# A change to a kernel

A Trainium2 kernel in raw Bass. Each change is traced through the code before it is run; then its result is given, and at the end why.

## The inputs

From the reference program:

~~~python
kernel_name = 'mk_gnn_ffn_d2_gnn_r8_1fa3ff'
~~~

The reference program's inputs, by name, type and shape:

~~~text
x: float32 [3750, 512]
src: int32 [60000]
dst: int32 [60000]
edge_type_8: int32 [60000]
edge_weight: float32 [60000]
L0_gnn_Wfc: float32 [8, 64, 512]
L0_gnn_Wa: float32 [8, 128]
L0_gnn_w1: float32 [256, 512]
L0_gnn_b1: float32 [256]
L0_gnn_w2: float32 [512, 256]
L0_gnn_b2: float32 [512]
L0_gnn_ln_g: float32 [512]
L0_gnn_ln_b: float32 [512]
L0_ffn_gate_weight: float32 [512, 16]
L0_ffn_w1: float32 [16, 512, 512]
L0_ffn_b1: float32 [16, 512]
L0_ffn_w2: float32 [16, 512, 512]
L0_ffn_b2: float32 [16, 512]
L1_gnn_W: float32 [512, 512]
L1_gnn_a_src: float32 [8, 64]
L1_gnn_a_dst: float32 [8, 64]
L1_gnn_et_emb: float32 [8, 8]
L1_gnn_ln_gamma: float32 [512]
L1_gnn_ln_beta: float32 [512]
L1_ffn_Wr: float32 [8, 512]
L1_ffn_br: float32 [8]
L1_ffn_W1: float32 [8, 512, 256]
L1_ffn_b1: float32 [8, 256]
L1_ffn_W2: float32 [8, 256, 512]
L1_ffn_b2: float32 [8, 512]
~~~

## The kernel

This version passes the check below. Parts that the changes do not touch are left out, as marked.

~~~python
from contextlib import ExitStack
import concourse.bass as bass
from concourse import mybir
F32 = mybir.dt.float32
BF16 = mybir.dt.bfloat16
I32 = mybir.dt.int32
ALU = mybir.AluOpType
ACT = mybir.ActivationFunctionType
AX = mybir.AxisListType.X
P = 128
N = 3750
D = 512
KC = D // P
NT = -(-N // P)
NPAD = NT * P
H, DH = 8, 64
E = 60000
CH = 16
GE = 256
J = GE // P
GC = 15
CL = GC * GE
EPAD = CH * CL
NG = EPAD // GE
NGR = -(-E // GE)
SB = 2 * GE
TBLK = 5
HD = D // 2
GS = GC - 2 * TBLK
SBT = 6
LEAD = 4
DR = 5
PICKS = CH * TBLK
PICKS_BEFORE = (3, 0)
TURNS_AT = ({**{22 + 3 * n: ("d", n) for n in range(GC - 1)}, 72: ("d", GC - 1), **{m: ("g", i) for i, m in enumerate((4, 9, 14, 38, 54))}},
            {**{4 + 4 * n: ("d", n) for n in range(GC - 1)}, 78: ("d", GC - 1), **{m: ("g", i) for i, m in enumerate((2, 7, 21, 37, 53))}})
OH = 4
HT = NT // 2
STEPS = NGR + NT - 1
# ... lines 40 to 48 stand in the diff
AHEAD = 3
PAD_DST = NPAD - 1
EPS = 1e-5
BIG = 1.0e30
TB = 3
NB = NT // TB
BT = TB * P
DFF0 = 256
E0 = 16
CAP = N // E0 * 2
Q0 = 4
# ... lines 60 to 63 left out
CB = 6
NEVER = 9999.0
assert TBLK * 2 + GS == GC and all(len(a) == GC + GS for a in TURNS_AT) and HT * H <= P and HT * 2 == NT
assert NT % TB == 0 and MT % TB == 0 and NT % CB == 0 and OS <= MS < HEAD and J == 2 and PQ * Q0 == CAP and NG >= NGR and P * CH * GC * J == EPAD
class Chain:
    def __init__(self, eng, sem):
        self.eng, self.sem, self.base, self.k, self.i, self.per = eng, sem, 0, 0, None, 0
# ... lines 71 to 82 left out
def wait_here(eng, sem, value, passed):
    eng.wait_ge(sem, value)
    eng.sem_inc(passed, 1)
def bcast_last(ap, n):
    return ap.unsqueeze(len(ap.shape)).to_broadcast([*ap.shape, n])
class Core:
    pass
def setup(k):
    nc = k.nc
    with ExitStack() as ctx:
        sem = lambda n: nc.alloc_semaphore(name="setup_" + n)
# ... lines 94 to 102 left out
        with nc.Block() as block:
            @block.gpsimd
            def _(pool):
                chain = Chain(pool, pool_chain)
                g = nc.gpsimd
                iota = lambda out, pattern, base=0, up=0: g.iota(out, pattern=pattern, base=base, channel_multiplier=up, allow_small_or_imprecise_dtypes=True)
                g.iota(gate_i[:, :], pattern=[[0, 1]], base=0, channel_multiplier=1)
                iota(k.steps[:, :], [[1, STEPS]])
                iota(k.node[:, :], [[P, NT]], up=1)
                iota(q7[:, :], [[0, CH], [1, H]])
                iota(spread_at[:, :], [[1, HT * H + P]], base=-HT * H)
                g.memset(one_i[:, :], 1)
                chain(g.iota(shifts[:, :], pattern=[[-1, 30]], base=29, channel_multiplier=0))
                pool.sem_inc(consts_ready, 1)
# ... lines 117 to 124 left out
            def _(dve):
# ... lines 126 to 128 left out
                v.memset(k.zero_bf[:, :], 0.0)
                dve.wait_ge(consts_ready, 1)
                v.tensor_single_scalar(pmod_i[:, 0:1], gate_i[:, :], H - 1, ALU.bitwise_and)
                chain(v.tensor_single_scalar(pmod_i[:, 1:2], gate_i[:, :], 3, ALU.logical_shift_right))
                v.tensor_copy(k.iota_bf[:, :], k.iota)
                v.tensor_copy(k.pid[:, :], gate_i[:, :])
                v.tensor_copy(k.lanes[:, 0:1], gate_i[:, :])
                v.tensor_scalar(k.lanes[:, 1:2], k.node[:, 0:1], float(P), None, ALU.add)
                v.tensor_tensor(k.bits[:, :], one_i[:, :], shifts[:, :], ALU.logical_shift_left)
                v.tensor_scalar(k.valid[:, :], k.node[:, :], float(N), None, ALU.is_lt)
                chain(v.tensor_copy(pmod[:, :], pmod_i[:, :]))
                v.tensor_scalar(k.spread[:, :], spread_at[:, :], pmod[:, 0:1], None, ALU.is_equal)
                v.tensor_copy(k.kind[:, :], pmod[:, 0:1])
                v.tensor_copy(k.half_tile[:, 0:1], pmod[:, 1:2])
                v.tensor_scalar(k.half_tile[:, 1:2], pmod[:, 1:2], float(HT), None, ALU.add)
                v.tensor_scalar(k.head_sel[:, :], k.iota[:, 0:H], pmod[:, 0:1], None, ALU.is_equal)
                v.tensor_scalar(k.head_sel_t[:, :], q7[0:H, :], k.pid[0:H, 0:1], None, ALU.is_equal)
                v.tensor_scalar(k.chunk_sel[:, 1:CH + 1], k.iota[:, 0:CH], pmod[:, 1:2], None, ALU.is_equal)
def normalise(k, out, t):
    return k.nc.vector.tensor_scalar(out, k.x[:, t, :], k.mv[:, t, 0:1], k.rstd[:, bass.ds(t, 1)], ALU.subtract, ALU.mult)
def front(k, name, layer, I, w_dram, a_src_dram, a_dst_dram):
    nc = k.nc
    slope = 0.01 if layer == 0 else 0.2
    with ExitStack() as ctx:
        sem = lambda n: nc.alloc_semaphore(name=name + n)
# ... lines 154 to 157 left out
        spread_out = k.alpha
        wide = sb("wide", [P, CL + 2], F32)
# ... lines 160 to 170 left out
        ck, cmp, freed, steps_f = (k.alpha[:, n * STEPS:(n + 1) * STEPS] for n in range(4))
        steps_i = k.alpha[:, 4 * STEPS:6 * STEPS].bitcast(I32).rearrange("p (a n) -> p a n", a=2)
        kt, kg, g256 = k.alpha[:, 6 * STEPS:6 * STEPS + NT], k.alpha[:, 6 * STEPS + NT:6 * STEPS + 2 * NT], k.alpha[:, 7 * STEPS:8 * STEPS]
        S = TBLK * SB
# ... lines 175 to 182 left out
        hn_t = lambda c, at: (k.alpha[:, at] if c == KC - 1 else edge[:, c, at])
# ... lines 184 to 235 left out
        with nc.Block() as block:
            @block.sync
            def _(sp):
                def load_x(b):
                    rows = I["x"] if layer == 0 else k.x_rows
                    last = NT // SBT - 1
                    full = SBT - 1 if layer == 0 and b == last else SBT
                    sp.dma_start(k.x[:, b * SBT:b * SBT + full, :],
                                 rows[b * SBT * P:(b * SBT + full) * P, :].rearrange("(t p) d -> p t d", p=P)).then_inc(x_loaded[b], 16)
                    if layer == 0 and b == last:
# ... lines 246 to 262 left out
                for c in range(CH):
                    rows = slice(c * H, (c + 1) * H)
                    if layer == 0:
                        sp.dma_start(wide[rows, :].bitcast(I32), I["dst_list"][c * CL:(c + 1) * CL + 2].partition_broadcast(H)).then_inc(wide_loaded, 16)
                    else:
                        sp.dma_start(wide[rows, 0:CL], I["weight_list"][c * CL:(c + 1) * CL].partition_broadcast(H)).then_inc(wide_loaded, 16)
# ... lines 269 to 305 left out
            def _(pool):
                def pick(i):
                    for j in range(J):
                        for c in range(CH):
# ... lines 310 to 313 left out
                            pool.indirect_dma_start(picked[:, at:at + H], None, k.src_scores[:, :],
                                                    bass.IndirectOffsetOnAxis(k.src_chunks[:, n:n + 1], 0)).then_inc(gathered[i * J + j], 16)
# ... lines 316 to 328 left out
                for n in range(NT):
                    if n % 8 == 4:
                        pool.wait_ge(scattered, 16 * n)
                    pool.indirect_dma_start(k.first_scores[:, :], bass.IndirectOffsetOnAxis(k.first_edge[:, n:n + 1], 0),
# ... lines 333 to 338 left out
            def _(dve):
# ... lines 340 to 385 left out
                dst = wide[:, :].bitcast(I32)
                def make_bounds(step):
                    if step == 0:
                        dve.wait_ge(wide_loaded, 16 * CH)
                        chain(v.tensor_tensor(bounds[:, PREV, :], dst[:, 0:CL], dst[:, 1:CL + 1], ALU.is_equal))
                    elif step == 1:
                        chain(v.tensor_tensor(bounds[:, NEXT, :], dst[:, 2:CL + 2], dst[:, 1:CL + 1], ALU.is_equal))
# ... lines 393 to 398 left out
                def count_ends(t):
                    chain(v.tensor_scalar(cmp[:, 0:NGR - 1], g256[:, 0:NGR - 1], incl[:, t:t + 1], 0.0, ALU.is_lt, ALU.add, accum_out=kt[:, t:t + 1]))
                def count_steps(t):
                    v.scalar_tensor_tensor(freed[0:1, 0:NGR], k.steps[0:1, 0:NGR], kg[0:1, t:t + 1], freed[0:1, 0:NGR], ALU.is_ge, ALU.add)
                    chain(v.scalar_tensor_tensor(ck, k.steps[:, :], kt[:, t:t + 1], ck, ALU.is_gt, ALU.add))
                if layer == 0:
# ... lines 405 to 407 left out
                    v.tensor_scalar(upper, src_i, float(HT * P), None, ALU.is_ge)
                    chain(v.tensor_single_scalar(part_i[:, 1, :], src_i, 7, ALU.logical_shift_right))
                    v.scalar_tensor_tensor(split[:, 0, :], upper, float(P), part_i[:, 0, :], ALU.mult, ALU.add)
                    chain(v.scalar_tensor_tensor(split[:, 1, :], upper, -float(HT), part_i[:, 1, :], ALU.mult, ALU.add))
                    dve.sem_inc(parts_ready, 1)
                    v.tensor_single_scalar(part_i[:, 0, :], dst_i, P - 1, ALU.bitwise_and)
                    chain(v.tensor_single_scalar(part_i[:, 1, :], dst_i, 7, ALU.logical_shift_right))
                    chain(v.tensor_copy(lo_hi, part_i))
                    lanes = k.ps[7][:, 0:P]
                    chain(v.tensor_copy(lanes, k.iota))
                    for b in range(NOH):
# ... lines 419 to 421 left out
                        v.tensor_tensor(oh_lo[:, b % 2], bcast_last(lo_hi[:, 0, at], P), lanes.unsqueeze(1).to_broadcast([P, TO, P]), ALU.is_equal)
                        v.tensor_tensor(oh_hi[:, b % 2], bcast_last(lo_hi[:, 1, at], NT), lanes[:, 0:NT].unsqueeze(1).to_broadcast([P, TO, NT]),
                                        ALU.is_equal).then_inc(onehots_made, 1)
                    dve.wait_ge(onehots_used, NOH)
                    chain(v.tensor_copy(hist, k.ps[5][:, 0:NT]))
                    dve.sem_inc(hist_ready, 1)
                    v.tensor_scalar(empty, hist, 0.0, None, ALU.is_equal)
                    v.tensor_scalar(dump, k.node[:, :], float(EPAD), None, ALU.add)
# ... lines 430 to 438 left out
                    dve.sem_inc(first_ready, 1)
                else:
                    dve.wait_ge(kinds_loaded, 16 * CH + 16)
                    v.tensor_tensor(by_kind[:, :, :], et[:, :].unsqueeze(1).to_broadcast([P, CH, H]), bcast_last(k.chunk_sel[:, 1:CH + 1], H), ALU.mult)
                    chain(v.tensor_scalar(e[:, :], e[:, :].bitcast(I32), k.kind[:, 0:1], None, ALU.is_equal))
                    dve.sem_inc(kinds_ready, 1)
                    dve.wait_ge(wide_loaded, 16 * CH)
                    for m in range(MP):
                        at = piece(m)
                        dve.wait_ge(kinds_spread, m + 1)
                        v.scalar_tensor_tensor(wide[:, at], k.ps[5 + m % 2][:, 0:at.stop - at.start], 1.0, wide[:, at], ALU.add, ALU.mult).then_inc(mod_read, 1)
# ... lines 450 to 452 left out
                if layer == 0:
                    v.memset(ck, 0.0)
                    v.tensor_scalar(freed, k.steps[:, :], 3.0, None, ALU.add)
                    chain(v.tensor_scalar(g256, k.steps[:, :], float(GE), float(GE), ALU.mult, ALU.add))
                for m in range(PICKS + 1):
# ... lines 458 to 466 left out
                    if m < PICKS:
# ... lines 468 to 472 left out
                        for half in range(2):
                            ins = v.tensor_scalar(onehot[:, m % OH, half, :], row_slots[c % 2][:, 0, b * SB:(b + 1) * SB], k.lanes[:, half:half + 1], None, ALU.is_equal)
                        ins.then_inc(onehot_ready, 1)
                    if m >= 1:
                        c, b, u = (m - 1) // TBLK, (m - 1) % TBLK, (m - 1) % 2
                        if b == 0:
                            dve.wait_ge(tiles_loaded[c % 2], c // 2 * 16 + 16)
                        if m >= 3:
                            dve.wait_ge(block_done, m - 2)
                        dve.wait_ge(selected, m)
                        v.scalar_tensor_tensor(masked[0:HT * H, u, :], row_slots[c % 2][0:HT * H, 1, b * SB:(b + 1) * SB], k.half_tile[0:HT * H, 0:1],
# ... lines 484 to 497 stand in the diff
                    pe.wait_ge(hn_ready, n + 1)
                    if n >= 2:
                        pe.wait_ge(hn_t_ready, n - 1)
                    for c in range(KC):
                        mm = nc.tensor.transpose(k.ps[n % 2][:, c * P:(c + 1) * P], hn[:, n % 2, c * P:(c + 1) * P], k.ident[:, :])
                    mm.then_inc(hn_turned, 1)
                def score(g):
                    tiles = group_tiles(g)
                    pe.wait_ge(hn_t_ready, tiles[-1] + 1)
                    if g >= 2:
                        pe.wait_ge(s_taken, g - 1)
# ... lines 509 to 577 left out
                for m in range(PICKS + 1):
                    if m < PICKS:
# ... lines 580 to 582 left out
                        for part in range(3):
                            for half in range(2):
                                mm = nc.tensor.matmul(k.ps[5 + m % 2][0:HT * H, :], parts[:, part, half, :], onehot[:, m % OH, half, :],
                                                      start=(part == 0 and half == 0), stop=(part == 2 and half == 1))
# ... lines 587 to 596 left out
            def _(act):
# ... lines 598 to 604 left out
                def take_scores(g):
# ... lines 606 to 611 left out
                    nc.scalar.copy(s_t[:, g % 2, 0:w_], k.ps[2 + g % 2][0:2 * H, 0:w_]).then_inc(s_taken, 1)
                root(0)
                root(1)
                for n in range(NT):
# ... lines 616 to 620 left out
                    nc.scalar.copy(edge[:, :, at], turned_x[:, 0:KC - 1, :])
                    nc.scalar.copy(k.alpha[:, at], turned_x[:, KC - 1, :]).then_inc(hn_t_ready, 1)
# ... lines 623 to 626 left out
                for n in range(NT):
# ... lines 628 to 632 left out
                    nc.scalar.copy(z[:, n % 2, :], k.ps[3 + n % 2][:, :]).then_inc(z_copied, 1)
# ... lines 634 to 638 left out
                for m, (kind, n) in enumerate(turn_order):
# ... lines 640 to 645 left out
                    nc.scalar.copy(out, k.ps[0][:, 0:GE]).then_inc(turn_copied, 1)
                    if kind == "d" and n + DR < GC:
                        load_dst(n + DR)
                for b in range(TBLK):
                    act.wait_ge(block_done, (CH - 1) * TBLK + b + 1)
                    nc.scalar.copy(e[:, b * SB:(b + 1) * SB], sums[b])
# ... lines 652 to 654 left out
        av = k.alpha[:, :].rearrange("p (c g j h) -> p c g j h", c=CH, g=GC, j=J)
        TURNS = GC * J
        TR = PT
        with nc.Block() as block:
# ... lines 659 to 662 left out
            def _(dve):
# ... lines 664 to 696 left out
                if layer == 1:
                    chain(v.tensor_tensor(e[:, :], e[:, :], wide[:, 0:CL], ALU.mult))
# ... lines 699 to 733 left out
def aggregate(k, name, layer):
    nc = k.nc
    with ExitStack() as ctx:
        sem = lambda n: nc.alloc_semaphore(name=name + n)
        sb = lambda n, s, d: ctx.enter_context(nc.sbuf_tensor(name + n, s, d))
        zg = sb("zg", [P, SLOTS, J, D], F32)
        msg = sb("msg", [P, MS, J * 2, HW], F32)
        onehot = sb("onehot", [P, OS - 1, J, P], F32)
        spare = [a[:, :, :].rearrange("p t h -> p (t h)")[:, 0:P] for a in (k.s_src, k.s_dst)]
        lanes_of = lambda m, j: onehot[:, m, j, :] if m < OS - 1 else spare[j]
        prepared, msg_ready, summed, evicted, cleared, chain_sem = (
# ... lines 745 to 771 stand in the diff
                for n in range(STEPS):
                    evict(n)
# ... lines 774 to 780 stand in the diff
                for g in range(NGR):
                    r = g % SLOTS
                    if g >= SLOTS:
                        pool.wait_ge(slot_free, g - SLOTS + 1)
                    for j in range(J):
                        n = g * J + j
                        if n >= IN_FLIGHT:
                            f, i = divmod(n - IN_FLIGHT, J)
                            pool.wait_ge(gathered[f % SLOTS][i], (f // SLOTS + 1) * 16)
                        pool.indirect_dma_start(zg[:, r, j, :], None, k.z_rows[:, :],
                                                bass.IndirectOffsetOnAxis(k.src_groups[:, n:n + 1], 0)).then_inc(gathered[r][j], 16)
            @block.sync
            def _(sp):
                def free(n):
                    steps = sp.value_load(k.group_freed[0:1, n:n + 1], min_val=3, max_val=STEPS + 2)
                    sp.wait_ge(msg_ready, steps)
                    sp.sem_inc(slot_free, 1)
                for g in range(NGR):
                    for j in range(J):
                        sp.wait_ge(gathered[g % SLOTS][j], (g // SLOTS + 1) * 16)
                    sp.sem_inc(group_ready, 1)
                    if AHEAD <= g < AHEAD + NGR - SLOTS:
                        free(g - AHEAD)
# ... lines 804 to 824 stand in the diff
                inv = k.den_inv[:, :].rearrange("p (u h) -> p u h", h=H // 2)
                if layer == 0:
                    chain(v.tensor_scalar(inv, den, 1e-30, None, ALU.max))
                else:
                    chain(v.tensor_scalar(inv, den, 1e-10, None, ALU.add))
# ... lines 830 to 839 stand in the diff
                pe.sem_inc(summed, HEAD)
# ... lines 841 to 854 stand in the diff
    return a.rearrange("p t (a n) -> p (t a) n", a=2)
def tile_moments(k, chain, mv, stat, src):
    v = k.nc.vector
    for j in range(TB):
        ins = v.bn_stats(stat[:, j, :], src[:, j, :])
    chain(ins)
    for j in range(TB):
        ins = v.bn_aggr(mv[:, j, :], stat[:, j, :])
    return ins
def add_branch(k, dve, chain, n, res, mv, std, std_ready, gain, offset):
    v = k.nc.vector
# ... lines 866 to 885 left out
def renorm(k, act, n, xn, shift, x_ready, xn_ready):
    act.wait_ge(x_ready, n + 1)
    for j in range(TB):
        t = n * TB + j
        ins = k.nc.scalar.activation(xn[:, j, :], k.x[:, t, :], ACT.Identity, bias=shift[:, t:t + 1], scale=k.rstd[:, t:t + 1])
    ins.then_inc(xn_ready, 1)
def finish_layer0(k, I):
    nc = k.nc
    name = "fin0_"
    with ExitStack() as ctx:
        sem = lambda n: nc.alloc_semaphore(name=name + n)
# ... lines 897 to 907 left out
        room = k.alpha[:, :]
# ... lines 909 to 922 left out
        with nc.Block() as block:
# ... lines 924 to 940 left out
            def _(dve):
                v = nc.vector
                chain = Chain(dve, chain_sem)
                def divide(n):
                    a = node_sums(k, n * TB, TB).rearrange("p u (h d) -> p u h d", d=DH)
                    inv = k.den_inv[:, n * (TB * H):(n + 1) * (TB * H)].rearrange("p (u h) -> p u h", h=H // 2)
                    v.tensor_tensor(a, a, bcast_last(inv, DH), ALU.mult).then_inc(g_ready, 1)
# ... lines 948 to 953 left out
                def receive(n):
                    a = node_sums(k, n * TB, TB)
                    dve.wait_ge(y_turned, n * TB + TB)
                    chain(v.tensor_tensor(res.rearrange("p t (a n) -> p t a n", a=2), a.rearrange("p (t a) n -> p t a n", a=2),
                                          rowp[:, 0, :].rearrange("p (a n) -> p a n", a=2).unsqueeze(1).to_broadcast([P, TB, 2, HD]), ALU.add))
# ... lines 959 to 984 left out
            def _(act):
                chain = Chain(act, act_chain)
                def norm(n):
                    for j in range(TB):
                        t = n * TB + j
                        ins = nc.scalar.activation(hn[:, n % 2, j, :], k.x[:, t, :], ACT.Identity, bias=shift1[:, t:t + 1], scale=k.rstd[:, t:t + 1])
                    ins.then_inc(hn_ready, 1)
                def expo(n):
                    act.wait_ge(g_ready, n + 1)
                    chain(nc.scalar.activation(halves(ex[:, :, :]), node_sums(k, n * TB, TB), ACT.Relu, scale=-1.0))
                    nc.scalar.activation(ex[:, :, :], ex[:, :, :], ACT.Exp, scale=-1.0).then_inc(ex_ready, 1)
                def take(turned, n, out, at):
                    for j in range(TB):
                        act.wait_ge(turned, n * TB + (j + 1))
                        nc.scalar.copy(out[:, :, j * P:(j + 1) * P], k.ps[(at + j) % 2][:, :].rearrange("p (c n) -> p c n", c=KC)).then_inc(turn_copied, 1)
# ... lines 1000 to 1100 left out
def finish_layer1(k, I):
    nc = k.nc
    name = "fin1_"
    with ExitStack() as ctx:
        sem = lambda n: nc.alloc_semaphore(name=name + n)
# ... lines 1106 to 1110 left out
        x_t = k.alpha[:, 0:KC * BT].rearrange("p (c n) -> p c n", c=KC)
        zeros = k.alpha[:, KC * BT:KC * BT + D]
# ... lines 1113 to 1122 left out
        with nc.Block() as block:
# ... lines 1124 to 1139 left out
            def _(dve):
# ... lines 1141 to 1143 left out
                dve.sem_inc(shift_ready, 1)
                for n in range(NB):
                    a = node_sums(k, n * TB, TB)
                    heads = a.rearrange("p u (h d) -> p u h d", d=DH)
                    inv = k.den_inv[:, n * (TB * H):(n + 1) * (TB * H)].rearrange("p (u h) -> p u h", h=H // 2)
                    chain(v.tensor_tensor(heads, heads, bcast_last(inv, DH), ALU.mult))
# ... lines 1150 to 1162 left out
            def _(act):
                def norm(n):
                    for j in range(TB):
                        t = n * TB + j
                        ins = nc.scalar.activation(hn[:, n % 2, j, :], k.x[:, t, :], ACT.Identity, bias=shift[:, t:t + 1], scale=k.rstd[:, t:t + 1])
                    ins.then_inc(hn_ready, 1)
                def take(n):
                    if n > 0:
                        act.wait_ge(scored, n)
                    for j in range(TB):
                        act.wait_ge(x_turned, n * TB + (j + 1))
                        nc.scalar.copy(x_t[:, :, j * P:(j + 1) * P], k.ps[j][:, :].rearrange("p (c n) -> p c n", c=KC)).then_inc(turn_copied, 1)
# ... lines 1175 to 1210 left out
def choose_tokens(k, I):
    nc = k.nc
    name = "choose_"
    with ExitStack() as ctx:
        sem = lambda n: nc.alloc_semaphore(name=name + n)
# ... lines 1216 to 1238 left out
        with nc.Block() as block:
# ... lines 1240 to 1248 left out
            def _(dve):
# ... lines 1250 to 1254 left out
                v.tensor_tensor(logits[:, :, :], logits[:, :, :], bcast_last(red[:, :], E0), ALU.subtract).then_inc(to_act, 1)
# ... lines 1256 to 1262 left out
                chain(v.tensor_tensor(by_expert, logits[:, :, :], bcast_last(red[:, :], E0), ALU.mult))
                chain(v.tensor_tensor(by_expert, by_expert, bcast_last(k.valid[:, :], E0), ALU.mult))
                chain(v.tensor_tensor(by_expert, by_expert, bcast_last(vm1[:, :], E0), ALU.add))
# ... lines 1266 to 1270 left out
                with dve.Fori(0, 15) as b:
                    chain.enter(b, per)
                    bits = step_bits[:, bass.ds(b, 1), :].rearrange("p a d -> p (a d)")
                    low = step_bits[:, bass.ds(b, 1), 0:1].rearrange("p a d -> p (a d)").to_broadcast([P, E0])
                    chain(v.tensor_tensor(cand[:, :, :], thr[:, :].unsqueeze(1).to_broadcast([P, 3, E0]), bcast_last(bits, E0), ALU.bitwise_or))
                    chain(v.tensor_tensor(at_least[:, :, :, :], aff[:, :, :].unsqueeze(1).to_broadcast([P, 3, E0, NT]),
                                          bcast_last(cand[:, :, :].bitcast(F32), NT), ALU.is_ge))
                    chain(v.tensor_reduce(count[:, :, :], at_least[:, :, :, :], AX, ALU.add))
                    dve.sem_inc(to_pe, 1)
                    dve.wait_ge(from_pe, b + 1)
                    chain(v.tensor_scalar(flag[:, :, :], k.ps[0][:, 0:3 * E0].rearrange("p (d e) -> p d e", d=3), float(CAP), None, ALU.is_ge))
# ... lines 1282 to 1285 left out
                level = bcast_last(thr[:, :].bitcast(F32), NT)
                v.tensor_tensor(sel[:, 0, :, :], aff[:, :, :], level, ALU.is_gt)
                chain(v.tensor_tensor(sel[:, 1, :, :], aff[:, :, :], level, ALU.is_equal))
                dve.sem_inc(to_pe, 1)
# ... lines 1290 to 1300 left out
                chain(v.tensor_tensor(incl[:, 1], incl[:, 1], bcast_last(count[:, 0, :], NT), ALU.add))
# ... lines 1302 to 1313 left out
                chain(v.tensor_scalar(tmp_q, pos[:, :, :], float(PQ), None, ALU.is_ge))
                for q in range(2, Q0):
                    chain(v.scalar_tensor_tensor(tmp_q, pos[:, :, :], float(q * PQ), tmp_q, ALU.is_ge, ALU.add))
                v.tensor_tensor(in_quarter[:, :, :, :].rearrange("p e t q -> p (e t) q"), bcast_last(flat(tmp_q), Q0),
                                k.iota[:, 0:Q0].unsqueeze(1).to_broadcast([P, W, Q0]), ALU.is_equal)
                chain(v.scalar_tensor_tensor(place[:, :, :], tmp_q, -float(PQ), pos[:, :, :], ALU.mult, ALU.add))
                v.tensor_tensor(by_quarter[:, :, :, :, :].rearrange("p e t q f -> p (e t) q f"),
                                bcast_last(in_quarter[:, :, :, :].rearrange("p e t q -> p (e t) q"), 5),
# ... lines 1322 to 1337 left out
def experts0(k, I):
# ... lines 1339 to 1342 left out
    with ExitStack() as ctx:
        sem = lambda n: nc.alloc_semaphore(name=name + n)
# ... lines 1345 to 1357 left out
            sem(n) for n in ("chain", "turned", "xg_t_ready", "h_ready", "h_done", "y_ready", "y_done"))
# ... lines 1359 to 1365 left out
        b1_col = lambda e, f: b1[:, :, :].rearrange("p e f -> p (e f)")[:, bass.ds(e * F + f, 1)]
        gate_col = lambda e, q: k.slot_gate[:, :, :].rearrange("p e q -> p (e q)")[:, bass.ds(e * Q0 + q, 1)]
        tokens = k.slot_token[:, :, :].rearrange("p e q -> p (e q)")
        gates = k.slot_gate[:, :, :].rearrange("p e q -> p (e q)")
        with nc.Block() as block:
# ... lines 1371 to 1381 left out
            def _(pool):
                def gather(n, u):
                    wait_here(pool, gather_tok_ready, n + 1, passed)
                    for q in range(Q0):
                        pool.indirect_dma_start(xg[:, u, q, :], None, k.hn_rows[:, :],
                                                bass.IndirectOffsetOnAxis(gather_tok[:, u, q:q + 1], 0)).then_inc(gathered[u], 16)
                def body(i, last):
                    for u in range(U):
                        if not last:
# ... lines 1391 to 1393 left out
                        for q in range(Q0):
                            pool.indirect_dma_start(k.x_rows[:, :], bass.IndirectOffsetOnAxis(add_tok[:, u, q:q + 1], 0),
                                                    y[:, u, q, :], None, compute_op=ALU.add).then_inc(added, 16)
                        pool.wait_ge(added, i * (U * Q0 * 16) + (u + 1) * Q0 * 16)
                        pool.sem_inc(added_all, 1)
# ... lines 1399 to 1404 left out
            def _(dve):
                v = nc.vector
                chain = Chain(dve, chain_sem)
                def place_list(n, b):
                    at = k.place[:, :, :].rearrange("p e t -> p (e t)")[:, bass.ds(n * NT, NT)]
                    v.tensor_tensor(placed[:, b], bcast_last(at, PQ), k.iota_bf[:, 0:PQ].unsqueeze(1).to_broadcast([P, NT, PQ]),
                                    ALU.is_equal).then_inc(placed_ready, 1)
                def read_list(n, b):
                    dve.wait_ge(list_copied, n + 1)
                    at = bass.ds(n * Q0, Q0)
                    v.tensor_tensor(part[:, 1, :], listed[:, b, :, 4], listed[:, b, :, 3], ALU.add)
                    chain(v.scalar_tensor_tensor(part[:, 0, :], listed[:, b, :, 1], float(P), listed[:, b, :, 0], ALU.mult, ALU.add))
                    v.tensor_tensor(gates[:, at], part[:, 1, :], listed[:, b, :, 2], ALU.add)
                    chain(v.tensor_copy(tokens[:, at], part[:, 0, :]))
                def body(i, lists, last):
                    for u in range(U):
# ... lines 1421 to 1425 left out
                        v.tensor_copy(add_tok[:, u, :], tokens[:, bass.ds(e * Q0, Q0)]).then_inc(add_tok_ready, 1)
                        dve.wait_ge(w_loaded[u], i * 48 + 48)
                        for q in range(Q0):
                            dve.wait_ge(y_ready, i * (U * Q0) + (u * Q0 + q + 1))
                            if q == 0 and not last:
                                v.tensor_copy(gather_tok[:, u, :], tokens[:, bass.ds(e * Q0 + U * Q0, Q0)]).then_inc(gather_tok_ready, 1)
# ... lines 1432 to 1435 left out
                dve.sem_inc(added_all, U)
                dve.sem_inc(y_done, U * Q0)
# ... lines 1438 to 1453 left out
            def _(act):
                def take(n):
                    for q in range(Q0):
                        act.wait_ge(turned, n * Q0 + (q + 1))
                        nc.scalar.copy(xg_t[:, :, q * PQ:(q + 1) * PQ],
                                       k.ps[q][:, 0:KC * PQ].rearrange("p (c n) -> p c n", c=KC)).then_inc(xg_t_ready, 1)
                def take_list(n, bank, b):
                    act.wait_ge(list_summed, n + 1)
                    nc.scalar.copy(listed[:, b, :, :].rearrange("p q f -> p (q f)"), k.ps[bank][0:PQ, 0:Q0 * 5]).then_inc(list_copied, 1)
                def body(i, lists, last):
                    for u in range(U):
# ... lines 1465 to 1467 left out
                        if not (last and u == U - 1):
# ... lines 1469 to 1480 left out
            def _(pe):
# ... lines 1482 to 1491 left out
                def sum_list(n, bank, b):
                    pe.wait_ge(placed_ready, n + 1)
                    for t in range(NT):
                        mm = nc.tensor.matmul(k.ps[bank][0:PQ, 0:Q0 * 5], placed[:, b, t, :],
                                              k.by_quarter[:, bass.ds(n, 1), t, :, :].rearrange("p a q f -> p (a q f)"),
                                              start=(t == 0), stop=(t == NT - 1))
                    mm.then_inc(list_summed, 1)
                def body(i, lists, last):
                    for u in range(U):
                        pe.wait_ge(w_loaded[u], i * 48 + 48)
                        pe.wait_ge(xg_t_ready, i * (U * Q0) + (u * Q0 + Q0))
                        if not last:
# ... lines 1504 to 1508 left out
                        if not (last and u == U - 1):
# ... lines 1510 to 1537 left out
def route1(k, I):
    nc = k.nc
    name = "route1_"
    with ExitStack() as ctx:
        sem = lambda n: nc.alloc_semaphore(name=name + n)
# ... lines 1543 to 1550 left out
        both = sb("both", [P, E1, NT], F32)
# ... lines 1552 to 1576 left out
        with nc.Block() as block:
# ... lines 1578 to 1586 left out
            def _(pool):
                g = nc.gpsimd
                g.iota(tile_at[:, :], pattern=[[P, MT]], base=0, channel_multiplier=0, allow_small_or_imprecise_dtypes=True)
                g.iota(dump[:, :], pattern=[[P, 2]], base=MT * P, channel_multiplier=1, allow_small_or_imprecise_dtypes=True).then_inc(consts, 1)
            @block.vector
            def _(dve):
# ... lines 1593 to 1600 left out
                v.tensor_tensor(lg[:, :, :], lg[:, :, :], bcast_last(red[:, :], E1), ALU.subtract).then_inc(to_act, 1)
# ... lines 1602 to 1604 left out
                chain(v.tensor_tensor(lg[:, :, :], lg[:, :, :], bcast_last(red[:, :], E1), ALU.mult))
# ... lines 1606 to 1616 left out
                v.tensor_tensor(k.weights[:, :, :], top[:, :, 0:2], bcast_last(red[:, :], 2), ALU.mult)
                expert = k.iota[:, 0:E1].unsqueeze(1).to_broadcast([P, NT, E1])
                for s in range(2):
                    ins = v.tensor_tensor(oh[:, s, :, :], expert, bcast_last(top_f[:, s, :], E1), ALU.is_equal)
                chain(ins)
                for s in range(2):
                    ins = v.tensor_tensor(oh[:, s, :, :], oh[:, s, :, :], bcast_last(k.valid[:, :], E1), ALU.mult)
# ... lines 1624 to 1657 left out
                dve.sem_inc(named_ready, 1)
                for b in range(PIECES):
# ... lines 1660 to 1662 left out
                    v.tensor_tensor(low[:, b % LOWS, :, :], bcast_last(slot_bf[:, 0, at], P), k.iota_bf[:, :].unsqueeze(1).to_broadcast([P, WB, P]),
                                    ALU.is_equal).then_inc(low_ready, 1)
# ... lines 1665 to 1689 left out
def experts1(k, I):
    nc = k.nc
    name = "exp1_"
    with ExitStack() as ctx:
        sem = lambda n: nc.alloc_semaphore(name=name + n)
# ... lines 1695 to 1705 left out
        R = MT // TB
        with nc.Block() as block:
            @block.sync
            def _(sp):
                rows = k.slot_out[0:MT * P].rearrange("(t p) d -> t p d", p=P)
                sp.sem_inc(y_free, TB)
                with sp.Fori(0, R) as i:
# ... lines 1713 to 1716 left out
                    sp.sem_inc(y_free, TB)
            @block.gpsimd
            def _(pool):
                for n in range(MT):
                    if n >= TB:
                        pool.wait_ge(turned, n + 1)
                    pool.indirect_dma_start(xin[:, n % TB, :], None, k.hn_rows[:, :],
                                            bass.IndirectOffsetOnAxis(k.slot_tokens[:, n:n + 1], 0)).then_inc(x_loaded[n % TB], 16)
# ... lines 1725 to 1760 left out
            def _(pe):
# ... lines 1762 to 1790 left out
                pe.sem_inc(y_done, TB)
                pe.sem_inc(x_t_ready, TB)
                pe.sem_inc(g_ready, TB)
                pe.sem_inc(turned, TB)
# ... lines 1795 to 1807 left out
def combine1(k, out):
    nc = k.nc
    name = "combine_"
    with ExitStack() as ctx:
        sem = lambda n: nc.alloc_semaphore(name=name + n)
# ... lines 1813 to 1816 left out
        chain_sem = sem("chain")
        gathered = [sem(f"gathered{j}") for j in range(CB)]
        R = NT // CB
        with nc.Block() as block:
# ... lines 1821 to 1836 left out
            def _(pool):
                with pool.Fori(0, R) as i:
                    for j in range(CB):
                        wait_here(pool, idx_ready, i * CB + (j + 1), passed)
                        for s in range(2):
                            pool.indirect_dma_start(yg[:, j, s, :], None, k.slot_out[:, :],
                                                    bass.IndirectOffsetOnAxis(idx[:, j, s:s + 1], 0)).then_inc(gathered[j], 16)
            @block.sync
            def _(sp):
                with sp.Fori(0, R - 1) as i:
                    sp.wait_ge(x_done, i * CB + CB)
                    sp.dma_start(out[0:(R - 1) * CB * P, :].rearrange("(i j p) d -> i p j d", j=CB, p=P)[i],
                                 k.x[:, bass.ds(i * CB, CB), :]).then_inc(stored, 16)
                sp.wait_ge(x_done, NT)
                last = (R - 1) * CB
                sp.dma_start(out[last * P:(NT - 1) * P, :].rearrange("(j p) d -> p j d", p=P), k.x[:, last:NT - 1, :]).then_inc(stored, 16)
                sp.dma_start(out[(NT - 1) * P:N, :], k.x[0:N - (NT - 1) * P, NT - 1, :]).then_inc(stored, 16)
                sp.wait_ge(stored, 16 * (R + 1))
def build(nc, I, out):
    k = Core()
    k.nc = nc
    with ExitStack() as ctx:
        sb = lambda n, s, d: ctx.enter_context(nc.sbuf_tensor(n, s, d))
        k.banks = ctx.enter_context(nc.psum_tensor("bank", [P, 8, 512], F32))
        k.ps = [k.banks[:, b, :] for b in range(8)]
# ... lines 1862 to 1874 left out
        k.before = sb("before", [P, P], F32)
        k.steps = sb("steps", [P, STEPS], F32)
        k.iota = k.steps[:, 0:P]
# ... lines 1878 to 1882 left out
        k.lanes = sb("lanes", [P, 2], F32)
# ... lines 1884 to 1892 left out
        k.step_group = sb("step_group", [1, STEPS + 2], I32)
        k.step_tile = sb("step_tile", [1, LATE + STEPS], I32)
        k.group_freed = sb("group_freed", [1, NGR], I32)
        k.zero_bf = sb("zero_bf", [P, P], BF16)
        k.step_base = sb("step_base", [P, STEPS], F32)
# ... lines 1898 to 1914 left out
        for layer in range(2):
            w, a_src, a_dst = (("L0_gnn_WfcT", "L0_gnn_a_src", "L0_gnn_a_dst"), ("L1_gnn_WT", "L1_gnn_a_src", "L1_gnn_a_dst"))[layer]
            with ExitStack() as gnn:
                k.alpha = gnn.enter_context(nc.sbuf_tensor(f"alpha{layer}", [P, NG * J * H], F32))
                stage(front, f"front{layer}_", layer, I, I[w], I[a_src], I[a_dst])
                k.acc_all = gnn.enter_context(nc.sbuf_tensor(f"acc{layer}", [P, (NT + 1) * 2, HW], F32))
# ... lines 1921 to 1959 left out
    I = {n: nc.dram_tensor("in_" + n, v.shape, mb.dt.from_np(v.dtype), kind="ExternalInput").ap() for n, v in arrays.items()}
# ... lines 1961 to 1964 left out
~~~

## The check

Each version is built for the chip and then run in the instruction-level simulator with its race detector on. The run must end, and the outputs must be finite and agree with the reference within bounds. A version can fail by a data race, a semaphore race, a deadlock, NaN or inf, wrong values, a read of memory that it has not written, or a refusal by the build. The simulator fills memory that was never written with NaN and refuses most reads of bytes that still belong to an earlier tile. The race detector takes semaphore waits and drains, with what follows from them, as order. Queue order serves between TensorE's matmuls and transposes, except in the row-tile case below; on another engine it does not order a compute instruction's write after an earlier compute instruction's read, whatever the distance. It also counts as data races, when nothing orders them, two engines on one PSUM bank and 32-partition quadrant, reads included; two matmuls from different row tiles of one tiling mode into one bank and quadrant; and two Pool instructions in which different Q7 cores both read or both write the same 16 partitions, the cores being counted from each operand's start partition. A wait on an engine's compute instruction covers its earlier compute instructions. Most reads of SBUF or PSUM bytes last written under another tensor's name are refused, padding included.

## Change 1, to the kernel above

~~~diff
--- before.py
+++ after.py
@@ -40,9 +40,10 @@
 HEAD = 6
 MS = 4
 OS = 3
-COEF = 3
+SCALE_BLOCK = 16
+SCALE_RING = 64
 SLOTS = 8
-IN_FLIGHT = 2
+IN_FLIGHT = 3
 LATE = 1
 HD = D // 2
 HW = HD + H // 2
@@ -484,14 +485,22 @@
                                                k.ps[5 + u][0:HT * H, :], ALU.is_equal, ALU.mult).then_inc(mask_done, 1)
                 if layer == 0:
                     v.tensor_copy(steps_i[:, 1, :], ck)
-                    v.tensor_scalar(k.step_base[:, :], ck, float(P), None, ALU.mult)
+                    chain(v.tensor_scalar(k.step_base[:, :], ck, float(P), None, ALU.mult))
+                    tile, third, last = steps_i[0:1, 1, :], steps_i[0:1, 0, :], steps_f[0:1, :]
+                    packed = k.step_tile[:, LATE:]
+                    v.tensor_scalar(packed, tile, 512.0, 272.0, ALU.mult, ALU.add)
+                    chain(v.tensor_scalar(third, tile, 43.0, None, ALU.mult))
+                    chain(v.tensor_single_scalar(third, third, 7, ALU.logical_shift_right))
+                    chain(v.scalar_tensor_tensor(third, third, -3.0, tile, ALU.mult, ALU.add))
+                    v.tensor_scalar(last, third, 2.0, None, ALU.is_equal)
+                    chain(v.scalar_tensor_tensor(packed, third, -238.0, packed, ALU.mult, ALU.add))
+                    chain(v.scalar_tensor_tensor(packed, last, 336.0, packed, ALU.mult, ALU.add))
                     chain(v.tensor_tensor(steps_f, k.steps[:, :], ck, ALU.subtract))
                     chain(v.tensor_copy(steps_i[:, 0, :], steps_f))
-                    v.memset(k.step_tile[:, 0:LATE], 0)
+                    v.memset(k.step_tile[:, 0:LATE], 272)
                     v.memset(k.step_group[:, STEPS:], 0)
                     v.tensor_copy(k.group_freed[:, :], freed[0:1, 0:NGR])
-                    v.tensor_copy(k.step_group[:, 0:STEPS], steps_i[0:1, 0, :])
-                    chain(v.tensor_copy(k.step_tile[:, LATE:], steps_i[0:1, 1, :]))
+                    chain(v.tensor_copy(k.step_group[:, 0:STEPS], steps_i[0:1, 0, :]))
             @block.tensor
             def _(pe):
                 def turn(n):
@@ -745,27 +754,24 @@
             sem("prepared"), sem("msg_ready"), sem("summed"), sem("evicted"), sem("cleared"), sem("chain"))
         group_ready, slot_free = sem("group_ready"), sem("slot_free")
         gathered = [[sem(f"gathered{r}_{j}") for j in range(J)] for r in range(SLOTS)]
-        lanes = k.ps[4][:, 0:P]
-        scale = [k.ps[5 + u][:, 0:J * H] for u in range(COEF)]
+        lanes = k.iota[:, :]
+        scales = k.banks[:, 6:8, :].rearrange("p b n -> p (b n)")
+        scales_ready = sem("scales_ready")
         zslots = zg[:, :, :, :].rearrange("p r j d -> p r (j d)")
         with nc.Block() as block:
             @block.scalar
             def _(act):
                 def evict(n):
                     act.wait_ge(evicted, n + 1)
-                    t = act.value_load(k.step_tile[0:1, bass.ds(n, 1)], min_val=0, max_val=NT - 1)
+                    x = act.value_load(k.step_tile[0:1, n:n + 1], min_val=0, max_val=(NT - 1) * 512 + 272)
                     act.wait_ge(summed, n + (HEAD - 1))
-                    nc.scalar.copy(k.acc_all[:, bass.ds(t * 2, 2), :], k.banks[:, bass.ds(((t + 1) & 1) * 2, 2), 0:HW]).then_inc(evicted, 1)
+                    nc.scalar.copy(k.acc_all[:, bass.ds((x >> 9) * 2, 2), :], k.banks[:, bass.ds((x >> 6) & 6, 2), 0:HW]).then_inc(evicted, 1)
                 def prepare(n):
-                    if n >= COEF:
-                        act.wait_ge(msg_ready, n)
                     g = act.value_load(k.step_group[0:1, bass.ds(n, 1)], min_val=0, max_val=NGR - 1)
                     act.wait_ge(summed, n + (HEAD - MS + 1))
                     coef = k.alpha[:, bass.ds(g * (J * H), J * H)]
-                    nc.scalar.copy(msg[:, n % MS, :, HD:HW], coef.rearrange("p (u h) -> p u h", u=J * 2))
-                    nc.scalar.copy(scale[n % COEF], coef).then_inc(prepared, 1)
+                    nc.scalar.copy(msg[:, n % MS, :, HD:HW], coef.rearrange("p (u h) -> p u h", u=J * 2)).then_inc(prepared, 1)
                 act.sem_inc(evicted, 1)
-                act.sem_inc(msg_ready, 2)
                 act.wait_ge(cleared, 1)
                 prepare(0)
                 prepare(1)
@@ -774,7 +780,7 @@
                     prepare(n + 2)
                 evict(STEPS)
                 act.wait_ge(summed, STEPS + HEAD)
-                nc.scalar.copy(k.acc_all[:, NT * 2:, :], k.banks[:, (NT - 1) % 2 * 2:(NT - 1) % 2 * 2 + 2, 0:HW]).then_inc(evicted, 1)
+                nc.scalar.copy(k.acc_all[:, NT * 2:, :], k.banks[:, (NT - 1) % 3 * 2:(NT - 1) % 3 * 2 + 2, 0:HW]).then_inc(evicted, 1)
                 act.wait_ge(evicted, STEPS + 3)
             @block.gpsimd
             def _(pool):
@@ -804,21 +810,28 @@
             @block.vector
             def _(dve):
                 v = nc.vector
-                v.memset(k.banks[:, 0:4, :], 0.0)
-                v.tensor_copy(lanes, k.iota[:, :]).then_inc(cleared, 1)
-                dve.wait_ge(cleared, 1)
+                v.memset(k.banks[:, 0:6, :], 0.0).then_inc(cleared, 1)
+                def load_scales(b):
+                    g, wide = b * SCALE_BLOCK, min(SCALE_BLOCK, NGR - b * SCALE_BLOCK) * J * H
+                    at = g % SCALE_RING * J * H
+                    return v.tensor_copy(scales[:, at:at + wide], k.alpha[:, g * J * H:g * J * H + wide]).then_inc(scales_ready, 1)
+                dve.sem_inc(msg_ready, 2)
+                load_scales(0)
                 for n in range(STEPS):
                     m = n % MS
+                    if n % SCALE_BLOCK == 0 and n < NGR:
+                        dve.wait_ge(scales_ready, n // SCALE_BLOCK + 1)
+                    if n % SCALE_BLOCK == SCALE_BLOCK // 2 and n + SCALE_BLOCK // 2 < NGR:
+                        load_scales(n // SCALE_BLOCK + 1)
                     g = dve.value_load(k.step_group[0:1, n:n + 1], min_val=0, max_val=NGR - 1)
                     dve.wait_ge(summed, n + 1 + HEAD - OS)
                     for j in range(J):
                         v.tensor_scalar(lanes_of(n % OS, j), lanes, k.step_base[:, n:n + 1],
                                         k.dst_groups[:, bass.ds(g * J + j, 1)], ALU.add, ALU.is_equal)
-                    dve.wait_ge(prepared, n + 1)
                     dve.wait_ge(group_ready, g + 1)
                     z = zslots[:, bass.ds(g & (SLOTS - 1), 1), :].rearrange("p a (u h d) -> p (a u) h d", h=H // 2, d=DH)
                     v.tensor_tensor(msg[:, m, :, 0:HD].rearrange("p u (h d) -> p u h d", d=DH), z,
-                                    bcast_last(scale[n % COEF].rearrange("p (u h) -> p u h", u=J * 2), DH), ALU.mult).then_inc(msg_ready, 1)
+                                    bcast_last(scales[:, bass.ds((g & (SCALE_RING - 1)) * (J * H), J * H)].rearrange("p (u h) -> p u h", u=J * 2), DH), ALU.mult).then_inc(msg_ready, 1)
                 chain = Chain(dve, chain_sem)
                 dve.wait_ge(evicted, STEPS + 3)
                 den = k.acc_all[:, 2:, HD:HW]
@@ -830,10 +843,10 @@
                 chain(v.reciprocal(k.den_inv[:, :], k.den_inv[:, :]))
             @block.tensor
             def _(pe):
-                bank = lambda t, half: bass.ds((t & 1) * 2 + half, 1)
-                def open_tile(t):
+                bank = lambda b, half: bass.ds(b + half, 1)
+                def open_tile(b):
                     for half in range(2):
-                        mm = nc.tensor.matmul(k.banks[:, bank(t, half), 510:512].rearrange("p a n -> p (a n)"), k.zero_bf[:, :], k.zero_bf[:, 0:2],
+                        mm = nc.tensor.matmul(k.banks[:, bank(b, half), 510:512].rearrange("p a n -> p (a n)"), k.zero_bf[:, :], k.zero_bf[:, 0:2],
                                               start=True, stop=True, skip_group_check=True)
                     return mm
                 pe.wait_ge(cleared, 1)
@@ -841,14 +854,15 @@
                 open_tile(0)
                 for n in range(STEPS):
                     m = n % MS
-                    t = pe.value_load(k.step_tile[0:1, n + LATE:n + LATE + 1], min_val=0, max_val=NT - 1)
+                    x = pe.value_load(k.step_tile[0:1, n + LATE:n + LATE + 1], min_val=0, max_val=(NT - 1) * 512 + 272)
                     pe.wait_ge(msg_ready, n + 3)
+                    pe.wait_ge(prepared, n + 1)
                     for j in range(J):
                         for half in range(2):
-                            nc.tensor.matmul(k.banks[:, bank(t, half), 0:HW].rearrange("p a n -> p (a n)"), lanes_of(n % OS, j), msg[:, m, j * 2 + half, :],
+                            nc.tensor.matmul(k.banks[:, bank(x & 6, half), 0:HW].rearrange("p a n -> p (a n)"), lanes_of(n % OS, j), msg[:, m, j * 2 + half, :],
                                              start=False, stop=True, skip_group_check=True)
-                    pe.wait_ge(evicted, n + 3)
-                    open_tile(t + 1).then_inc(summed, 1)
+                    pe.wait_ge(evicted, n + 2)
+                    open_tile((x >> 3) & 6).then_inc(summed, 1)
 def node_sums(k, t, n):
     return k.acc_all[:, t * 2 + 2:(t + n) * 2 + 2, 0:HD]
 def halves(a):
~~~

### Trace

1. Hunks in order.
- Constants: `COEF` goes; `SCALE_BLOCK` 16, `SCALE_RING` 64, `IN_FLIGHT` 3.
- `front`, DVE: `k.step_tile` becomes a packed word; scratch is `steps_i[0:1, 0]` and `steps_f[0:1]`; entry 0 is 272.
- `aggregate` names: `lanes` moves to SBUF `k.iota`; `scales` is banks 6–7; new `scales_ready`.
- ACT: `evict` decodes slot and bank; `prepare` loses the `msg_ready` wait and the PSUM copy; the preset of `msg_ready` leaves; the last copy reads a bank by `% 3`.
- DVE: memset of banks 0–5, `load_scales`, preset of `msg_ready`; the waits on `cleared` and `prepared` go.
- PE: banks from `x`; new wait on `prepared`; the `evicted` wait becomes `n + 2`.

2. Numbers. NT = 30, NGR = 235, STEPS = 264, HW = 260, J·H = 16. Step n has tile t = `ck[n]` and group g = n − t. The lines that fill `kt` in full are left out; the old two-bank scheme used the same `ck`, which this diff does not alter.

3. Packing. Is `t*43 >> 7` equal to t // 3? t = 2: 86 → 0; t = 3: 129 → 1; t = 26: 1118 → 8; t = 27: 1161 → 9; t = 29: 1247 → 9. So `third` ends as r = t % 3. The low bits are 272 − 238r + 336·[r = 2]:
- r = 0: 272; `x & 6` = 0, `(x >> 3) & 6` = 2, `(x >> 6) & 6` = 4.
- r = 1: 34; fields 2, 4, 0.
- r = 2: 132; fields 4, 0, 2.
These are the banks of t, t+1 and t−1. All low parts are under 512, so `x >> 9` = t. The largest word, 29·512 + 132 = 14980, is under `max_val` 15120, and exact in the fp32 ALU.

4. Order inside that DVE run. The body of `Chain.__call__` is left out; it is used throughout as increment plus wait. `steps_i[:, 1, :]` is written, then the newly chained `step_base` instruction covers it before `tile` is read. The unchained `packed` write is covered by the chained `third` multiply. `last` is covered by the chained −238 update before the 336 update reads it. That update is chained, so the rewrite of `steps_f` follows the read of `last`, and the rewrite of `steps_i[:, 0, :]` follows the reads of `third`. The memset of `step_tile[:, 0:1]` touches another element and falls under the final chain. All operands start at partition 0. Every hazard here has a chain between its two sides.

5. Can ACT and PE meet on a bank? `summed` = 6 + finished steps; `evicted` = 1 + finished evictions. `evict(n)` reads the word of step n−1, copies tile t(n−1) − 1, and waits `summed >= n + 5`, so steps 0..n−2 are complete and that tile is final.
- PE accumulation of step n writes bank pair t(n) % 3. Step n−1 waited `evicted >= n + 1`, so only `evict(n)` and `evict(n+1)` can run; they read t(n)−1 or t(n)−2, other pairs mod 3.
- `open_tile` of step n writes pair (t(n)+1) % 3 = (t(n)−2) % 3 after `pe.wait_ge(evicted, n + 2)`, which covers `evict(n)`, the last possible reader of t(n)−2. `evict(n+1)` reads t(n)−1; `evict(n+2)` needs `summed >= n + 7`, that is step n finished.
- First trips: `evict(0)` and `evict(1)` read banks 4–5, written by the memset and ordered by `act.wait_ge(cleared, 1)`; PE uses 0–1 and 2–3.
- Last: `evict(264)` reads tile 28 in banks 2–3 while step 263 writes 4–5 and opens 0–1. The final copy reads banks 4–5 after `summed >= 270`.
No trip puts both engines on one bank.

6. Written-bits. The Trainium skill, PSUM — Partial Sum Buffer, states that a first matmul clears the bits of its whole bank and leaves the data. Banks 0–1 are opened before the loop and each later pair during the preceding tile, so the first `start=False` matmul of a tile overwrites columns 0:260. Opening writes only columns 510:512, and never the pair under accumulation.

7. The scale ring. 64 × 16 = 1024 floats fill banks 6–7 exactly, and only DVE touches them. Block b is loaded at n = 16b − 8: block 1 at n = 8 to floats 256:512, block 4 at n = 56 to 0:256, block 14 at n = 216 (224 < 235) to 512:688 with 11 groups. That is 15 loads.
- Read after write: `dve.wait_ge(scales_ready, n // 16 + 1)` at n = 0, 16, …, 224 asks for 1..15, each already issued. Since g ≤ n and g ≤ 234, each read block is covered.
- Is a live block overwritten? Block b replaces groups up to 16b − 49; at the load g ≥ n − 29 = 16b − 37. Those groups are dead.
- Is the write ordered after the old reads? Queue order does not count. The last reader is at step ≤ 16b − 20. At step n−1 DVE waited `summed >= n + 3`, so PE finished step n−4 = 16b − 12, which waited `msg_ready >= n − 1`, the completion of DVE's multiply of step n−4 and its earlier ones. For b = 4: readers end by step 44, and the wait covers step 52. The margin is eight steps.

8. Operand legality. The same PSUM page allows VectorE one PSUM tensor input and 4-byte PSUM writes. `load_scales` writes fp32; the multiply has `z` in SBUF and one PSUM input, a 16-float run at a multiple of 16 that stays in one bank. `lanes` is `k.steps[:, 0:P]`, written under that name by the iota in `setup`. The Trainium skill, SBUF — State Buffer, notes that such an SBUF-to-SBUF op may hold the port shared with GpSimd; that delays descriptors for the length of one instruction only. Index ranges: slot up to 58:60 of 62, banks up to 6 + 2 = 8 by bound. How the builder lowers `>>` on a loaded value is not printed.

9. Removed waits. `act.wait_ge(msg_ready, n)` guarded the `scale` slots, now gone. `dve.wait_ge(cleared, 1)` guarded the PSUM `lanes`; DVE does not touch banks 0–5 again in the printed lines. `dve.wait_ge(prepared, …)` also carried ACT's `msg[..., 256:260]` to PE; `pe.wait_ge(prepared, n + 1)` now does so directly, with one increment per `prepare`. ACT's slot reuse waits `summed >= n + 3` (step n−4 done); DVE's waits `n + 4` (step n−3 done). ACT and DVE write disjoint columns.

10. `msg_ready`. The preset of 2 is now a sequencer increment on DVE, issued before any multiply that increments it, so value n + 3 still means step n is done, for PE and for `free`. One engine produces all increments.

11. Progress. PE step n needs `prepare(n)` (steps to n−4) and `evict(n)` (steps to n−2), both reachable in ACT's order. `prepare(265)` needs 268 ≤ 270. `evicted` ends at 1 + 265 + 1 = 267 = STEPS + 3. The waits form no cycle.

12. `IN_FLIGHT` = 3. n = 3 waits `gathered[0][0] >= 16`; n = 19 waits `gathered[0][0] >= 32`, issued at n = 16; n = 469 has f = 233 and waits `gathered[1][0] >= 480`. Each target was issued three DMAs earlier, and each semaphore gets its next DMA only after `slot_free`, which SP raises after its own wait on that semaphore. One DMA per semaphore is in flight.

13. Weighing. No printed line yields a race, a cycle, an unwritten read or a wrong index. The riskiest new access is `load_scales` overwriting a ring block that DVE read earlier; `dve.wait_ge(summed, n + 1 + HEAD - OS)` closes it through PE's `msg_ready` wait. Next is `open_tile`, closed by `pe.wait_ge(evicted, n + 2)`. The remaining exposure is a refusal by the build over the register shifts or the integer operands. The forecast is a pass.

Verdict before the run: it passes the check (chance of passing: 82 in 100).

### Result

The version passed the check. It also gave the right result on a Trainium2 chip.

## Why change 1 passed

A near version failed with a data race:

~~~text
PsumBankConflict: PSUM bank conflict (core 0): Activation WRITE(bank) and the earlier DVE READ(bank) both use PSUM bank 7, partitions 0-31, and nothing orders them: the earlier instruction is DVE instruction #627 and engine Activation is only synchronized with DVE instructions through #624.
Prior Instruction I-23122 : DVE TensorTensor out=[dt.float32@aggregate0_msg_set:[[4160, 128], [260, 4], [1, 256]]] in=[dt.float32@aggregate0_zg_set:R[DVE_tmp_23129][[8192, 128], [1, 1024]], dt.float32@bank_set+3584:[[4096, 128], [1, 16], [0, 64]]] op=AluOpType.mult  update:S[aggregate0_msg_ready]++1
[cut]
~~~

From that version to this one:

~~~diff
--- before.py
+++ after.py
@@ -41,5 +41,6 @@
 MS = 4
 OS = 3
-COEF = 3
+SCALE_BLOCK = 16
+SCALE_RING = 64
 SLOTS = 8
 IN_FLIGHT = 3
@@ -754,6 +755,7 @@
         group_ready, slot_free = sem("group_ready"), sem("slot_free")
         gathered = [[sem(f"gathered{r}_{j}") for j in range(J)] for r in range(SLOTS)]
-        lanes = k.ps[6][:, 0:P]
-        scale = [k.ps[7][:, u * P:u * P + J * H] for u in range(COEF)]
+        lanes = k.iota[:, :]
+        scales = k.banks[:, 6:8, :].rearrange("p b n -> p (b n)")
+        scales_ready = sem("scales_ready")
         zslots = zg[:, :, :, :].rearrange("p r j d -> p r (j d)")
         with nc.Block() as block:
@@ -766,13 +768,9 @@
                     nc.scalar.copy(k.acc_all[:, bass.ds((x >> 9) * 2, 2), :], k.banks[:, bass.ds((x >> 6) & 6, 2), 0:HW]).then_inc(evicted, 1)
                 def prepare(n):
-                    if n >= COEF:
-                        act.wait_ge(msg_ready, n)
                     g = act.value_load(k.step_group[0:1, bass.ds(n, 1)], min_val=0, max_val=NGR - 1)
                     act.wait_ge(summed, n + (HEAD - MS + 1))
                     coef = k.alpha[:, bass.ds(g * (J * H), J * H)]
-                    nc.scalar.copy(msg[:, n % MS, :, HD:HW], coef.rearrange("p (u h) -> p u h", u=J * 2))
-                    nc.scalar.copy(scale[n % COEF], coef).then_inc(prepared, 1)
+                    nc.scalar.copy(msg[:, n % MS, :, HD:HW], coef.rearrange("p (u h) -> p u h", u=J * 2)).then_inc(prepared, 1)
                 act.sem_inc(evicted, 1)
-                act.sem_inc(msg_ready, 2)
                 act.wait_ge(cleared, 1)
                 prepare(0)
@@ -813,9 +811,17 @@
             def _(dve):
                 v = nc.vector
-                v.memset(k.banks[:, 0:6, :], 0.0)
-                v.tensor_copy(lanes, k.iota[:, :]).then_inc(cleared, 1)
-                dve.wait_ge(cleared, 1)
+                v.memset(k.banks[:, 0:6, :], 0.0).then_inc(cleared, 1)
+                def load_scales(b):
+                    g, wide = b * SCALE_BLOCK, min(SCALE_BLOCK, NGR - b * SCALE_BLOCK) * J * H
+                    at = g % SCALE_RING * J * H
+                    return v.tensor_copy(scales[:, at:at + wide], k.alpha[:, g * J * H:g * J * H + wide]).then_inc(scales_ready, 1)
+                dve.sem_inc(msg_ready, 2)
+                load_scales(0)
                 for n in range(STEPS):
                     m = n % MS
+                    if n % SCALE_BLOCK == 0 and n < NGR:
+                        dve.wait_ge(scales_ready, n // SCALE_BLOCK + 1)
+                    if n % SCALE_BLOCK == SCALE_BLOCK // 2 and n + SCALE_BLOCK // 2 < NGR:
+                        load_scales(n // SCALE_BLOCK + 1)
                     g = dve.value_load(k.step_group[0:1, n:n + 1], min_val=0, max_val=NGR - 1)
                     dve.wait_ge(summed, n + 1 + HEAD - OS)
@@ -823,9 +829,8 @@
                         v.tensor_scalar(lanes_of(n % OS, j), lanes, k.step_base[:, n:n + 1],
                                         k.dst_groups[:, bass.ds(g * J + j, 1)], ALU.add, ALU.is_equal)
-                    dve.wait_ge(prepared, n + 1)
                     dve.wait_ge(group_ready, g + 1)
                     z = zslots[:, bass.ds(g & (SLOTS - 1), 1), :].rearrange("p a (u h d) -> p (a u) h d", h=H // 2, d=DH)
                     v.tensor_tensor(msg[:, m, :, 0:HD].rearrange("p u (h d) -> p u h d", d=DH), z,
-                                    bcast_last(scale[n % COEF].rearrange("p (u h) -> p u h", u=J * 2), DH), ALU.mult).then_inc(msg_ready, 1)
+                                    bcast_last(scales[:, bass.ds((g & (SCALE_RING - 1)) * (J * H), J * H)].rearrange("p (u h) -> p u h", u=J * 2), DH), ALU.mult).then_inc(msg_ready, 1)
                 chain = Chain(dve, chain_sem)
                 dve.wait_ge(evicted, STEPS + 3)
@@ -852,4 +857,5 @@
                     x = pe.value_load(k.step_tile[0:1, n + LATE:n + LATE + 1], min_val=0, max_val=(NT - 1) * 512 + 272)
                     pe.wait_ge(msg_ready, n + 3)
+                    pe.wait_ge(prepared, n + 1)
                     for j in range(J):
                         for half in range(2):
~~~

With six banks taken by the three accumulator pairs, the scales have only banks 6–7, and that is the likeliest place to break. The deciding rule is in the message and in the Trainium skill, PSUM — Partial Sum Buffer: two engines may not use one bank and quadrant at once, even on different columns.

The near version put all three slots in one bank: `scale = [k.ps[7][:, u * P:u * P + J * H] ...`. Before ACT's `nc.scalar.copy(scale[n % COEF], coef)`, the wait `act.wait_ge(msg_ready, n)`, with a preset of 2, covers DVE's multiplies through step n−3 only. That frees the slot, not the bank: steps n−2 and n−1 may still read bank 7. The message names the DVE side, the multiply reading `bank_set+3584` (7 × 512); the ACT side is likely that copy. In the original kernel the same wait sufficed, because `k.ps[5 + u]` gave each slot its own bank.

Here `load_scales` runs on DVE, so in the printed lines of `aggregate` no other engine uses banks 6–7. Reads follow `dve.wait_ge(scales_ready, n // SCALE_BLOCK + 1)`. Ring overwrites follow `dve.wait_ge(summed, n + 1 + HEAD - OS)`, through PE's wait on `msg_ready`. `pe.wait_ge(prepared, n + 1)` replaces the dropped DVE wait; omitting it was not run.

The trace in hindsight. Step 7 decided it: banks 6–7 stay with DVE, and both ring hazards close on waits. Step 5 closed the accumulator banks. The run settles the open doubts over `>>` on loaded values and the integer operands: the build accepted them, and the chip gave the right result. Step 2 rested on the left-out lines that fill `kt`; steps 5 and 7 took from them that the tile rises by at most one per step and ends at 29. Step 4 rested on the left-out body of `Chain.__call__`.

To carry over. When a change packs ring slots into fewer PSUM banks, list which engines touch each bank and check that the waits order the whole bank and quadrant, not just the slot's columns. A slot-reuse wait that covers only the reused slot's reads, and that sufficed with one bank per slot, does not by itself suffice once several slots, written by ScalarE and read by VectorE, share a bank and quadrant.
